# A change to a kernel

A Trainium2 kernel in raw Bass for eight cores. Each change is traced through the code before it is run; then its result is given, and at the end why.

## The inputs

From the reference program:

~~~python
kernel_name = 'mk_sandwich_d1_jaxref_4096_9d2f96'
def setup_inputs(seed: int = 0):
    np.random.seed(seed)
    _w = jnp.asarray
    def _L0_attn_setup():
        import jax, jax.numpy as jnp
        import numpy as np
        B, S, HID = (1, 2048, 4096)
        H, HK, D = (32, 8, 128)
        L = D // 4
        key = jax.random.key(seed)
        ks = jax.random.split(key, 7)
        s = 0.02
        return {'hidden_states': jax.random.normal(ks[0], (B, S, HID), jnp.float32), 'Wq': jax.random.normal(ks[1], (H * D, HID), jnp.float32) * s, 'Wk_down': jax.random.normal(ks[2], (HK * L, HID), jnp.float32) * s, 'Wv_down': jax.random.normal(ks[3], (HK * L, HID), jnp.float32) * s, 'Wk_up': jax.random.normal(ks[4], (HK * D, HK * L), jnp.float32) * s, 'Wv_up': jax.random.normal(ks[5], (HK * D, HK * L), jnp.float32) * s, 'Wo': jax.random.normal(ks[6], (HID, H * D), jnp.float32) * s}
    _L0_attn_in = _L0_attn_setup()
    def _L0_ffn_setup():
        import jax, jax.numpy as jnp
        import numpy as np
        N_EXPERTS = 28
        TOP_K = 2
        RANK = 8
        LORA_ALPHA = 16
        SCALING = LORA_ALPHA / RANK
        TEMP = 1.0
        key = jax.random.key(seed)
        ks = jax.random.split(key, 5)
        B, S, D_IN, D_OUT = (4, 2048, 4096, 4096)
        x = jax.random.normal(ks[0], (B, S, D_IN), dtype=jnp.float32)
        base_W = jax.random.normal(ks[1], (D_OUT, D_IN), dtype=jnp.float32) * (1.0 / np.sqrt(D_IN))
        gate_W = jax.random.normal(ks[2], (N_EXPERTS, D_IN), dtype=jnp.float32) * (1.0 / np.sqrt(D_IN))
        lora_A = jax.random.normal(ks[3], (N_EXPERTS, RANK, D_IN), dtype=jnp.float32) * (1.0 / np.sqrt(D_IN))
        lora_B = jax.random.normal(ks[4], (N_EXPERTS, D_OUT, RANK), dtype=jnp.float32) * 0.01
        return {'x': x, 'base_W': base_W, 'gate_W': gate_W, 'lora_A': lora_A, 'lora_B': lora_B}
    _L0_ffn_in = _L0_ffn_setup()
    _d = {
        "L0_attn_hidden_states": _L0_attn_in["hidden_states"],
        "L0_attn_Wq": _L0_attn_in["Wq"],
        "L0_attn_Wk_down": _L0_attn_in["Wk_down"],
        "L0_attn_Wv_down": _L0_attn_in["Wv_down"],
        "L0_attn_Wk_up": _L0_attn_in["Wk_up"],
        "L0_attn_Wv_up": _L0_attn_in["Wv_up"],
        "L0_attn_Wo": _L0_attn_in["Wo"],
        "L0_ffn_base_W": _L0_ffn_in["base_W"],
        "L0_ffn_gate_W": _L0_ffn_in["gate_W"],
        "L0_ffn_lora_A": _L0_ffn_in["lora_A"],
        "L0_ffn_lora_B": _L0_ffn_in["lora_B"],
    }
    _x0 = _d["L0_attn_hidden_states"]
    _d["L0_attn_hidden_states"] = jax.random.normal(jax.random.fold_in(jax.random.key(seed), 1), (2, 4096, 4096), dtype=_x0.dtype)
    del _x0
    return _d
~~~

## The kernel

This version passes the check below. Parts that the changes do not touch are left out, as marked.

~~~python
import math
import numpy as np
import concourse.bass as bass
import concourse.mybir as mybir
from concourse.bass_utils import run_bass_kernel_spmd
F32 = mybir.dt.float32
BF16 = mybir.dt.bfloat16
I32 = mybir.dt.int32
AF = mybir.ActivationFunctionType
AL = mybir.AluOpType
AX = mybir.AxisListType.X
SEQ = 4096
DM = 4096
EPS = 1e-5
SCALE = 1.0 / math.sqrt(128.0)
GSCALE = 2.0
NE = 28
KB = 1024
O_A = 16512
O_B = O_A + 64 * KB
O_C = O_B + 64 * KB
O_D = O_C + 32 * KB
O_E = O_D + 32 * KB
O_ONES, O_ID, O_B32, O_QRT, O_TRI, O_THR = O_E, O_E + 256, O_E + 512, O_E + 768, O_E + 832, O_E + 896
O_NCS = O_E + 928
O_SM = O_NCS + 160
O_BST = O_SM + 512
O_WS = O_BST + 384
O_R = O_WS + 1536
class T:
    pass
def tensors(nc):
    t = T()
    ein = lambda name, shape: nc.dram_tensor(name, shape, F32, kind="ExternalInput").ap()
# ... lines 35 to 46 left out
    t.OUT = nc.dram_tensor("OUT", [1024, DM], F32, kind="ExternalOutput").ap()
    t.RMD = nc.dram_tensor("RMD", [6, 2, 512], F32, kind="Internal").ap()
    internal = lambda name, shape, dt: nc.dram_tensor(name, shape, dt, kind="Internal").ap()
# ... lines 50 to 54 left out
    A = lambda name, shape, dt, off: nc.alloc_sbuf_tensor_at(name, shape, dt, offset=off)
# ... lines 56 to 107 left out
    t.PS = [nc.alloc_psum_tensor("ps%d" % i, [128, 1024], F32) for i in range(4)]
    S = nc.alloc_semaphore
# ... lines 110 to 147 left out
    t.w_ld = [S("w_ld%d" % i) for i in range(4)]
    t.w_mm = S("w_mm")
    t.y_mm, t.y_ev = S("y_mm"), S("y_ev")
    t.xa_ld = S("xa_ld")
# ... lines 152 to 162 left out
    t.outa_st = [S("outa_st0"), S("outa_st1")]
    t.outb_st = S("outb_st")
    return t
def bank(t, b):
    return t.PS[b // 2][:, (b % 2) * 512:(b % 2 + 1) * 512]
def bank16(t, b):
    return bank(t, b).bitcast(BF16)
class Piece:
    def __init__(self, kt, q0, off, strip):
        self.kt, self.q0, self.n, self.off, self.strip = kt, q0, 512 - q0, off, strip
def half_units(half):
    units = []
    if half == 1:
        for i in range(8):
            units.append([Piece(2 * i, 0, 0, False), Piece(2 * i + 1, 0, 512, False)])
    k0 = 16 * half
    banks = [[0]] + [[i, 16 - i] for i in range(1, 8)]
    for b in range(0, 8, 2):
        unit = []
        for j in range(2):
            off = j * 512
            for k in banks[b + j]:
                unit.append(Piece(k0 + k, 32 * k, off, True))
                off += 512 - 32 * k
        units.append(unit)
    units.append([Piece(k0 + 8, 256, 0, True)])
    return units
UNITS = half_units(0) + half_units(1)
NU = len(UNITS)
NU0 = 5
ZB = {6: (0, 4), 14: (5, 12), 17: (13, 17)}
NZ = len(ZB)
NSLOT = 3
NPR = 16
LAG = 5
MASKED = [any(p.strip for p in u) for u in UNITS]
NMASK = sum(MASKED)
def zbatch(n):
    h, u = divmod(n, NU)
    return h * NZ + sum(u > hi for lo, hi in ZB.values())
def masks_to(n):
    h, u = divmod(n, NU)
    return h * NMASK + sum(MASKED[:u + 1])
def z_plan(half):
    load, out, first = [0] * 4, [], [True] * 4
    units = UNITS[:NU0] if half == 0 else UNITS[NU0:]
    for unit in units:
        mine = []
        for p in unit:
            if half == 0 and p.kt == 0:
                for g in range(4):
                    mine.append([p, g, True, False])
                first = [False] * 4
                continue
            g = min(range(4), key=lambda x: (load[x], x))
            mine.append([p, g, first[g], False])
            load[g] += p.n
            first[g] = False
        out.append(mine)
    seen = [False] * 4
    for mine in reversed(out):
        for m in reversed(mine):
            if not seen[m[1]]:
                m[3] = seen[m[1]] = True
    return out
ZPLAN = z_plan(0) + z_plan(1)
def entries():
    out = []
    pre = [("V", 0, i) for i in range(8)]
    for g in range(8):
        items = []
        if g < 7:
            items += [("K", g + 1, i) for i in range(4)]
            p = g // 2 + 1
            if p < 4:
                items += [("V", p, (g % 2) * 4 + i) for i in range(4)]
        for uu in range(4 * NU):
            h, u = g * 4 + uu // NU, uu % NU
            out.append(("S", h, u))
            if h == 0 and u < 6:
                out += [pre.pop(0) for _ in range(2 if u < 2 else 1)]
            if u in (4, 8) and items and h > 0:
                out.append(items.pop(0))
        if g == 0:
            out += items
    return out
ENT = entries()
INDEX = {e: i for i, e in enumerate(ENT)}
S_NO = {}
for _e in ENT:
    if _e[0] == "S":
        S_NO[_e] = len(S_NO)
LATE = 3
def spreads():
    out = {}
    for h in range(32):
        out[INDEX["S", h, 6] + 2] = 2 * h
        out[INDEX["S", h, 17] + 2] = 2 * h + 1
    return out
SPREAD = spreads()
def half_steps():
    out = {}
    def put(j, *what):
        out.setdefault(j, []).append(what)
    for h in range(32):
        put(INDEX["S", h, 4] + 1, "o", h, 0)
        put(INDEX["S", h, 6] + LATE, "z", h, 0)
        put(INDEX["S", h, 17] + LATE, "o", h, 1)
        put(INDEX["S", h, 17] + LATE, "z", h, 1)
        e = INDEX["S", h, 6] + 2 + LATE
        put(e, "r", h, 0, 0)
        put(e + 1, "r", h, 0, 1)
        put(e + 2, "s", h, 0)
        e = INDEX["S", h, 17] + 2 + LATE
        put(e, "r", h, 1, 0)
        put(e + 2, "r", h, 1, 1)
        put(e + 3, "s", h, 1)
    return out
STEPS = half_steps()
def pass_of(stage, half, oc):
    return stage * 16 + half * 8 + oc
TRANS = {pass_of(st, 1 - st, 1 + k): (4 * st + k) for st in range(2) for k in range(4)}
LORA = {pass_of(0, 1, 5): 0, pass_of(1, 0, 5): 1}
def weight_stream():
    out, freed, used = [], [], 0
    for p in range(32):
        stage, oc = p // 16, p % 8
        for q in range(4):
            out.append(("WO" if stage == 0 else "BW", oc * 4 + q))
            if stage == 0 and q == 3:
                freed.append(("y_mm", 4 * (p + 1)))
            else:
                used += 1
                freed.append(("w_mm", used))
            if p in LORA and q == 0:
                out += [("AG", 0), ("AG", 1)]
                used += 1
                freed += [("w_mm", used), ("h_mm", LORA[p] + 1)]
    return out, freed
STREAM, FREED = weight_stream()
FIRST = {}
for _n, _e in enumerate(STREAM):
    if _e[0] != "AG":
        FIRST[(len(FIRST) // 4, len(FIRST) % 4)] = _n
RAW = 5
SUMS = list(range(RAW)) + [32, 33, 34, 35]
SUM_NO = {k: n for n, k in enumerate(SUMS)}
def gpsimd_program(nc, t):
    g = nc.gpsimd
    g.iota(t.IOTI[:, 0:32], pattern=[[4, 32]], base=0, channel_multiplier=-1)
    g.iota(t.IOTI[:, 32:160], pattern=[[1, 128]], base=0, channel_multiplier=-1)
    g.drain()
    g.tensor_copy(t.IOTF[:], t.IOTI[:])
    g.drain().then_inc(t.iota_rdy, 1)
    for qt in range(4):
        for hd in range(2):
            g.dma_start(out=t.WQ[hd][:, qt * 1024:(qt + 1) * 1024],
                        in_=t.WQ4[hd][:, qt * 1024:(qt + 1) * 1024]).then_inc(t.wqq_ld[qt * 2 + hd], 16)
        for k in range(4):
            p = qt * 4 + k
            g.dma_start(out=t.XT[:, p * 2048:(p + 1) * 2048], in_=t.XTO[p]).then_inc(t.xt_ld[p], 16)
    def wq_released(hd):
        if hd < RAW:
            g.wait_ge(t.cw_mm, SUM_NO[hd] + 1)
        g.wait_ge(t.qm_mm, hd + 1)
    for hd in range(2, 32):
        if hd >= 3:
            wq_released(hd - 3)
        g.dma_start(out=t.WQ[hd % 3][:], in_=t.WQ4[hd]).then_inc(t.wq_ld[hd % 3], 16)
        if 6 <= hd < 30:
            n = hd - 6
            g.wait_ge(t.sq_mm, 32)
            if n >= 2:
                g.wait_ge(t.tile_st, n - 1)
            g.dma_start(out=t.XS[n % 2][:], in_=t.XB[n]).then_inc(t.xs_ld[n % 2], 16)
        if 25 <= hd < 28:
            g.dma_start(out=t.WKV[hd - 25][:], in_=t.WKVD4[hd - 25]).then_inc(t.wkv_ld[hd - 25], 16)
    wq_released(29)
    g.dma_start(out=t.WKV[3][:], in_=t.WKVD4[3]).then_inc(t.wkv_ld[3], 16)
    for n in range(24):
        if n < 7:
            g.wait_ge(t.xo_mm, n + 1)
        else:
            m = n - 7
            if m % 4 < 3:
                g.wait_ge(t.xr_mm, (m // 4) * 3 + m % 4 + 1)
            else:
                g.wait_ge(t.kv_mm, 8 + 4 * (m // 4 + 1))
        g.dma_start(out=t.XR[n % 7][:], in_=t.XTB[n]).then_inc(t.xr_ld[n % 7], 16)
        if n == 6:
            g.wait_ge(t.kv_mm, 8)
            g.dma_start(out=t.WUP[:], in_=t.WKUV[:]).then_inc(t.wup_ld, 16)
    for n in range(32):
        g.dma_start(out=t.WOC[n], in_=t.WO[n]).then_inc(t.woc_st[n // 4], 16)
    for tile in range(8):
        g.dma_start(out=t.XOC[tile], in_=t.XOWN[tile * 128:(tile + 1) * 128, :]).then_inc(t.xoc_st, 16)
    for k in range(2):
        g.dma_start(out=t.AGC[k], in_=t.AG[k]).then_inc(t.agc_st, 16)
    for oc in range(8):
        g.dma_start(out=t.BMC[oc], in_=t.BM[oc]).then_inc(t.bmc_st, 16)
    for n in range(32):
        g.dma_start(out=t.BWC[n], in_=t.BW[n]).then_inc(t.bwc_st[n // 4], 16)
    g.wait_ge(t.xoc_st, 128)
    g.wait_ge(t.z_mm, 32 * NZ)
    def residual(tile):
        if tile > 0:
            g.wait_ge(t.x1_rdy, tile)
        g.dma_start(out=t.XRA[:], in_=t.XOC[tile]).then_inc(t.xa_ld, 16)
    def reload(tile):
        if tile < 2:
            g.wait_ge(t.x1_rdy, 8)
        else:
            g.wait_ge(t.out_rdy, 2 * (tile - 1))
        g.wait_ge(t.x1_st[tile], 16)
        g.dma_start(out=t.X1R[tile % 2][:], in_=t.X1D[tile]).then_inc(t.x1_ld[tile % 2], 16)
    def store(tile):
        for hf in range(2):
            g.wait_ge(t.out_rdy, 2 * tile + hf + 1)
            g.dma_start(out=t.OUT[tile * 128:(tile + 1) * 128, hf * 2048:(hf + 1) * 2048],
                        in_=t.OSTA[hf][:]).then_inc(t.outa_st[hf], 16)
    residual(0)
    for tile in range(4):
        residual(tile + 1)
        g.wait_ge(t.x1_rdy, tile + 1)
        g.dma_start(out=t.X1D[tile], in_=t.Y[tile][:]).then_inc(t.x1_st[tile], 16)
    for tile in range(5, 8):
        residual(tile)
    reload(0)
    reload(1)
    for tile in range(4):
        store(tile)
        if tile < 2:
            reload(tile + 2)
    for hf in range(2):
        g.wait_ge(t.outa_st[hf], 64)
def tensor_program(nc, t):
    pe = nc.tensor
    def chunk_sums(k, b):
        w = t.WQ[k % 3] if k < 32 else t.WKV[k - 32]
        for m in range(8):
            grp = m % 4
            mm = pe.matmul(bank(t, b)[grp * 32:(grp + 1) * 32, :], t.ONES[:, 0:32],
                           w[:, m * 512:(m + 1) * 512], start=(m < 4), stop=(m >= 4))
        mm.then_inc(t.cw_mm, 1)
    def column_sum(k, out):
        n = SUM_NO[k]
        pe.wait_ge(t.ws_rdy, n + 1)
        ws = t.WSH[:, (n % 2) * 256:(n % 2 + 1) * 256]
        pe.matmul(out, ws[:, 0:128], t.B32[:, 0:1], start=True, stop=False)
        pe.matmul(out, ws[:, 128:256], t.B32[:, 0:1], start=False, stop=True).then_inc(t.cs_mm, 1)
    def squares(c):
        pe.wait_ge(t.sq_rdy, c + 1)
        for e in range(2):
            mm = pe.matmul(bank(t, 6 + e), t.ONES[:], t.SQ[c % 4][:, e * 512:(e + 1) * 512],
                           start=(c == 0), stop=(c == 31))
        mm.then_inc(t.sq_mm, 1)
    pe.wait_ge(t.const_rdy, 1)
    for c in range(32):
        if c % 8 == 0:
            pe.wait_ge(t.wqq_ld[c // 8 * 2], 16)
            pe.wait_ge(t.wqq_ld[c // 8 * 2 + 1], 16)
        if c % 2 == 0:
            pe.wait_ge(t.xt_ld[c // 2], 16)
        for hd in range(2):
            for e in range(2):
                mm = pe.matmul(bank(t, 2 * hd + e), t.WQ[hd][:, c * 128:(c + 1) * 128],
                               t.XT[:, c * 1024 + e * 512:c * 1024 + (e + 1) * 512],
                               start=(c == 0), stop=(c == 31))
            if c == 31:
                mm.then_inc(t.qm_mm, 1)
        for e in range(2):
            mm = pe.matmul(bank(t, 4 + e), t.ONES[:],
                           t.XT[:, c * 1024 + e * 512:c * 1024 + (e + 1) * 512],
                           start=(c == 0), stop=(c == 31))
        if c == 31:
            mm.then_inc(t.own_mm, 1)
        if c > 0:
            squares(c - 1)
    squares(31)
    def q_product(hd, c, e):
        b0 = (4, 0, 2)[(hd - 2) % 3]
        return pe.matmul(bank(t, b0 + e), t.WQ[hd % 3][:, c * 128:(c + 1) * 128],
                         t.XT[:, c * 1024 + e * 512:c * 1024 + (e + 1) * 512],
                         start=(c == 0), stop=(c == 31))
    def q_ready(hd):
        pe.wait_ge(t.wq_ld[hd % 3], 16 * (hd // 3 + (1 if hd % 3 == 2 else 0)))
    pe.wait_ge(t.mean_rd, 1)
    q_ready(2)
    for c in range(32):
        for e in range(2):
            mm = q_product(2, c, e)
        if c == 31:
            mm.then_inc(t.qm_mm, 1)
        if c == 7:
            pe.wait_ge(t.var_rd, 1)
            chunk_sums(0, 6)
            chunk_sums(1, 7)
        if c == 23:
            column_sum(0, bank(t, 6)[:, 0:1])
            column_sum(1, bank(t, 7)[:, 0:1])
    pe.wait_ge(t.q_ev, 1)
    chunk_sums(2, 6)
    pe.wait_ge(t.q_ev, 2)
    q_ready(3)
    q_ready(4)
    for c in range(32):
        for hd in (3, 4):
            for e in range(2):
                mm = q_product(hd, c, e)
            if c == 31:
                mm.then_inc(t.qm_mm, 1)
            elif hd == 4:
                mm.then_inc(t.xt_mm, 1)
        if c == 7:
            column_sum(2, bank(t, 6)[:, 0:1])
            chunk_sums(3, 7)
        if c == 28:
            column_sum(3, bank(t, 7)[:, 0:1])
    pe.wait_ge(t.q_ev, 3)
    chunk_sums(4, 6)
    for half in range(2):
        for hd in (5, 6):
            if half == 0:
                pe.wait_ge(t.q_ev, hd - 2)
                q_ready(hd)
            for c in range(half * 16, half * 16 + 16):
                if hd == 5:
                    pe.wait_ge(t.xc_rdy, c + 1)
                for e in range(2):
                    mm = q_product(hd, c, e)
                if c == 31:
                    mm.then_inc(t.qm_mm, 1)
        if half == 0:
            column_sum(4, bank(t, 6)[:, 0:1])
    for hd in range(7, 32):
        pe.wait_ge(t.q_ev, hd - 2)
        q_ready(hd)
        for c in range(32):
            for e in range(2):
                mm = q_product(hd, c, e)
            if c == 31:
                mm.then_inc(t.qm_mm, 1)
            if hd >= 28 and c == 15:
                column_sum(hd + 4, bank(t, 6 + hd % 2)[:, 0:1])
        if 27 <= hd < 31:
            cg = hd - 27
            if cg >= 2:
                pe.wait_ge(t.ncs_rd, cg - 1)
            pe.wait_ge(t.wkv_ld[cg], 16)
            chunk_sums(32 + cg, 6 + cg % 2)
    def own_down(c, e, cg):
        mm = pe.matmul(bank(t, e * 4 + cg), t.WKV[cg][:, c * 128:(c + 1) * 128],
                       t.XT[:, c * 1024 + e * 512:c * 1024 + (e + 1) * 512],
                       start=(c == 0), stop=(c == 31))
        if c == 31:
            mm.then_inc(t.kv_mm, 1)
        return mm
    pe.wait_ge(t.q_ev, 31)
    for c in range(8):
        for e in range(2):
            for cg in range(2):
                own_down(c, e, cg)
    pe.wait_ge(t.q_ev, 33)
    pe.wait_ge(t.ncs_rd, 4)
    for c in range(8):
        for e in range(2):
            for cg in range(2, 4):
                mm = own_down(c, e, cg)
        if c % 4 == 3:
            mm.then_inc(t.xo_mm, 1)
    for c in range(8, 24):
        for e in range(2):
            for cg in range(4):
                mm = own_down(c, e, cg)
        if c % 4 == 3:
            mm.then_inc(t.xo_mm, 1)
    for e in range(2):
        for c in range(24, 32):
            for cg in range(4):
                mm = own_down(c, e, cg)
            if e == 1 and c == 27:
                mm.then_inc(t.xo_mm, 1)
    def k_item(a, b, ps):
        for j2 in range(2):
            for pair in range(2):
                kc = ((2 * b + j2) * 4 + pair) * 512
                mm = pe.matmul(ps[:, j2 * 512:(j2 + 1) * 512],
                               t.WUP[:, pair * 1024 + a * 128:pair * 1024 + (a + 1) * 128],
                               t.KCV[:, kc:kc + 512], start=(pair == 0), stop=(pair == 1))
        mm.then_inc(t.k_mm, 1)
    for i in range(6):
        for c in range(32):
            n = i * 4 + c // 8
            if c % 8 == 0:
                pe.wait_ge(t.xr_ld[n % 7], 16 * (n // 7 + 1))
            for cg in range(4):
                if c == 0:
                    pe.wait_ge(t.kv_ev, i * 4 + cg + 1)
                mm = pe.matmul(bank(t, (i % 2) * 4 + cg), t.WKV[cg][:, c * 128:(c + 1) * 128],
                               t.XR[n % 7][:, (c % 8) * 512:(c % 8 + 1) * 512],
                               start=(c == 0), stop=(c == 31))
                if c == 31:
                    mm.then_inc(t.kv_mm, 1)
            if c % 8 == 7 and c < 31:
                mm.then_inc(t.xr_mm, 1)
            if i == 5 and c in (15, 19, 23, 27):
                b = (c - 15) // 4
                if b == 0:
                    pe.wait_ge(t.wup_ld, 16)
                    pe.wait_ge(t.kv_ev, 28)
                if b >= 2:
                    pe.wait_ge(t.ka_ev, b - 1)
                k_item(0, b, t.PS[b % 2])
    def k_ready(a, n):
        pe.wait_ge(t.ka_ev, a * 4 + n)
    def v_ready(p, n):
        if p == 0:
            pe.wait_ge(t.va_ev, min(n, 4))
            if n > 4:
                pe.wait_ge(t.vd_ev, n - 4)
        else:
            pe.wait_ge(t.va_ev, 4 + (p - 1) * 8 + n)
    def slot_free(j):
        if j < 2:
            pe.wait_ge(t.ka_ev, 3 + j)
            return
# ... lines 589 to 662 left out
    def spread(m):
        pe.wait_ge(t.z_cp, m + 1)
        pe.matmul(bank(t, 7), t.B32[:], t.ZS[m % 2][:], start=True, stop=True).then_inc(t.n_mm, 1)
# ... lines 666 to 673 left out
    def wload(n):
        pe.wait_ge(t.w_ld[n % 4], 16 * (n // 4 + 1))
    def transposes(tile, b0):
        pe.wait_ge(t.x1_rdy, tile + 1)
        for k in range(4):
            for c8 in range(8):
                c = k * 8 + c8
                tp = pe.transpose(bank16(t, b0 + k)[:, c8 * 128:(c8 + 1) * 128],
                                  t.Y[tile][:, c * 128:(c + 1) * 128], t.IDENT[:])
            tp.then_inc(t.tp_mm, 1)
    def lora_rows(half, n, b0):
        pe.wait_ge(t.tpa_ev, 8 * half + 8)
        pe.wait_ge(t.tpv_ev, 8 * half + 8)
        for k in range(2):
# ... lines 688 to 694 left out
            if k == 0:
                mm.then_inc(t.w_mm, 1)
        mm.then_inc(t.h_mm, 1)
    def gated_rows(half, b0):
        pe.wait_ge(t.hs_rdy, half * 4 + 4)
        for tt in range(4):
            pe.transpose(bank16(t, b0)[:, 512 + tt * 128:512 + (tt + 1) * 128],
                         t.HS[tt][:, 0:128], t.IDENT[:])
            tp = pe.transpose(bank16(t, b0 + 1)[0:96, 512 + tt * 128:512 + (tt + 1) * 128],
                              t.HS[tt][:, 128:224], t.IDENT[:])
        tp.then_inc(t.hst_mm, 1)
# ... lines 706 to 721 left out
    def others_evicted(p):
        if p <= 16:
            pe.wait_ge(t.y_ev, 4 * p)
        else:
            pe.wait_ge(t.f_ev, 4 * (p - 16))
    def product(p, c, tt):
        half = p // 8 % 2
        q = (half * 32 + c) * 512 + tt * 128
        return pe.matmul(bank(t, p % 2 * 4 + tt), t.Q[:, q:q + 128],
                         t.W[FIRST[p, c // 8] % 4][:, (c % 8) * 512:(c % 8 + 1) * 512],
                         start=(c == 0), stop=(c == 31 and p < 16))
    def lora_out(p, tt):
        half, b = p // 8 % 2, (p - 16) % 2
        if tt == 0:
            pe.wait_ge(t.bm_ld[b], 16 * ((p - 16) // 2 + 1))
        q = half * 512 + tt * 128
        pe.matmul(bank(t, p % 2 * 4 + tt), t.HST[:, q:q + 128], t.BMS[b][:, 0:512], start=False, stop=False)
        pe.matmul(bank(t, p % 2 * 4 + tt), t.HST[0:96, 1024 + q:1024 + q + 128], t.BMS[b][0:96, 512:1024],
                  start=False, stop=True).then_inc(t.f_mm, 1)
    for p in range(31):
        other = (1 - p % 2) * 4
        for c in range(32):
# ... lines 744 to 755 left out
            if c % 8 == 7 and (c < 31 or p >= 16):
                mm.then_inc(t.w_mm, 1)
            if p in TRANS and c == 8:
                others_evicted(p)
# ... lines 760 to 821 left out
    def q_banks(hd):
        b0 = hd * 2 if hd < 2 else (4, 0, 2)[(hd - 2) % 3]
        v.wait_ge(t.qm_mm, hd + 1)
        return [bank(t, b0 + e) for e in range(2)]
# ... lines 826 to 840 left out
    def q_evict(hd):
        ps = q_banks(hd)
        for e in range(2):
            op = v.tensor_tensor(qv[:, :, hd, :, e], ps[e].rearrange("p (h i) -> p h i", h=2, i=256),
                                 t.ROWN[:, e * 512:(e + 1) * 512].rearrange("p (h i) -> p h i", h=2, i=256),
                                 AL.mult)
        op.then_inc(t.q_ev, 1)
    def centre(c):
        if c < 31:
            v.wait_ge(t.xt_mm, c + 1)
        else:
            v.wait_ge(t.qm_mm, RAW)
        x = t.XT[:, c * 1024:(c + 1) * 1024]
        v.tensor_tensor(x, x, t.MROWN[:], AL.subtract).then_inc(t.xc_rdy, 1)
# ... lines 855 to 868 left out
    def tile_factors(i):
        sm = t.SM[:, i * 20:(i + 1) * 20]
        mean = sm[:, 0:8].rearrange("p (t k) -> p t k", t=4, k=2)[:, :, 0]
        v.wait_ge(t.sd4_rdy, i + 1)
        v.reciprocal(sm[:, 12:16], sm[:, 8:12])
        v.drain()
        v.tensor_tensor(sm[:, 16:20], mean, sm[:, 12:16], AL.mult)
        v.drain().then_inc(t.rm_rdy, 1)
# ... lines 877 to 953 left out
    def item_evict(j, kind, a, b):
        if kind == "V" and a == 0 and b >= 4:
            v.wait_ge(t.v_mm, b + 1)
            v.tensor_copy(t.VF[0][:, b * 1024:(b + 1) * 1024], t.PS[j % NSLOT][:, 0:1024]).then_inc(t.vd_ev, 1)
# ... lines 958 to 989 left out
    def y_statistics(p):
        half, oc = p // 8, p % 8
        for tt in range(4):
            tile = half * 4 + tt
            v.wait_ge(t.y_ev, p * 4 + tt + 1)
            v.bn_stats(t.BSTY[:, tile * 48 + oc * 6:tile * 48 + oc * 6 + 6],
                       t.Y[tile][:, oc * 512:(oc + 1) * 512])
    def f_statistics(p, tt):
        half, oc = p // 8 % 2, p % 8
        tile = half * 4 + tt
        v.wait_ge(t.f_ev, (p - 16) * 4 + tt + 1)
        v.bn_stats(t.BSTY[:, tile * 48 + oc * 6:tile * 48 + oc * 6 + 6],
                   t.F[tile][:, oc * 512:(oc + 1) * 512])
    def group(no):
        return t.SM[:, (no % 5) * 24:(no % 5) * 24 + 24]
    def aggregate(no, tiles):
        sm = group(no)
        v.drain()
        for k, tile in enumerate(tiles):
            v.bn_aggr(sm[:, k * 2:k * 2 + 2], t.BSTY[:, tile * 48:(tile + 1) * 48])
        v.drain()
        n = len(tiles)
        return sm, sm[:, 0:2 * n].rearrange("p (t k) -> p t k", t=n, k=2)[:, :, 1]
    def shift(no, n):
        sm = group(no)
        v.wait_ge(t.ls_rdy, no + 1)
        v.reciprocal(sm[:, 16:16 + n], sm[:, 12:12 + n])
        v.drain()
        mean = sm[:, 0:2 * n].rearrange("p (t k) -> p t k", t=n, k=2)[:, :, 0]
        v.scalar_tensor_tensor(sm[:, 20:20 + n], mean, -1.0, sm[:, 16:16 + n], AL.mult, AL.mult)
        v.drain()
        return sm[:, 20:20 + n]
    def y_norm_factors(no, half):
        sm, var = aggregate(no, range(half * 4, half * 4 + 4))
        v.tensor_single_scalar(sm[:, 8:12], var, EPS, AL.add).then_inc(t.lv_rdy, 1)
        bias = shift(no, 4)
        if half == 0:
            v.wait_ge(t.mx_ld, 32)
        v.tensor_tensor(bias, bias, t.MX8[:, half * 4:half * 4 + 4], AL.subtract).then_inc(t.lr_rdy, 1)
    def add_residual(tile):
        v.wait_ge(t.yn_rdy, tile + 1)
        v.wait_ge(t.xa_ld, 16 * (tile + 1))
        for hf in range(2):
            cols = slice(hf * 2048, (hf + 1) * 2048)
            op = v.tensor_tensor(t.Y[tile][:, cols], t.Y[tile][:, cols], t.XRA[:, cols], AL.add)
        op.then_inc(t.x1_rdy, 1)
# ... lines 1036 to 1048 left out
    def x1_scale(no, half):
        v.wait_ge(t.ls_rdy, no + 1)
        v.reciprocal(t.R8[:, half * 4:half * 4 + 4], group(no)[:, 12:16])
    def ut_evict(tile, b0):
        half, tt = tile // 4, tile % 4
        ut = t.Q[:].rearrange("p (h c q) -> p h c q", h=2, c=32, q=512)
        for k in (1, 3):
            v.wait_ge(t.tp_mm, tile * 4 + k + 1)
            v.tensor_copy(ut[:, half, k * 8:(k + 1) * 8, tt * 128:(tt + 1) * 128],
                          bank16(t, b0 + k).rearrange("p (c q) -> p c q", c=8, q=128)).then_inc(t.tpv_ev, 1)
# ... lines 1059 to 1096 left out
    def inside(p):
        other = (1 - p % 2) * 4
        if p in TRANS:
            ut_evict(TRANS[p], other)
            if TRANS[p] % 4 == 0:
                x1_scale(1 + 2 * (p // 16), p // 16)
        if p in LORA:
            gate(LORA[p], other)
    def f_norm_factors(no, tiles):
        sm, var = aggregate(no, tiles)
        n = len(tiles)
        v.tensor_tensor(sm[:, 8:8 + n], var, t.VE8[:, tiles[0]:tiles[0] + n], AL.add).then_inc(t.lv_rdy, 1)
    def f_norm_shift(no, tiles):
        bias = shift(no, len(tiles))
        v.tensor_tensor(bias, bias, t.MX8[:, tiles[0]:tiles[0] + len(tiles)], AL.add).then_inc(t.lr_rdy, 1)
# ... lines 1112 to 1200 left out
    def y_evict(p):
        half, oc = p // 8, p % 8
        for tt in range(4):
            s.wait_ge(t.y_mm, p * 4 + tt + 1)
            s.activation(t.Y[half * 4 + tt][:, oc * 512:(oc + 1) * 512], bank(t, p % 2 * 4 + tt),
                         AF.Identity).then_inc(t.y_ev, 1)
    def f_evict(p, tt):
        half, oc = p // 8 % 2, p % 8
        tile = half * 4 + tt
        s.wait_ge(t.f_mm, (p - 16) * 4 + tt + 1)
        if p == 16:
            s.wait_ge(t.x1_st[tile], 16)
        s.activation(t.F[tile][:, oc * 512:(oc + 1) * 512], bank(t, p % 2 * 4 + tt), AF.Identity
                     ).then_inc(t.f_ev, 1)
    def group(no):
        return t.SM[:, (no % 5) * 24:(no % 5) * 24 + 24]
    def sd(no, n):
        sm = group(no)
        s.wait_ge(t.lv_rdy, no + 1)
        s.activation(sm[:, 12:12 + n], sm[:, 8:8 + n], AF.Sqrt).then_inc(t.ls_rdy, 1)
    def y_norm(no, tile):
        sm, k = group(no), tile % 4
        s.wait_ge(t.lr_rdy, 1 + tile // 4)
        s.activation(t.Y[tile][:], t.Y[tile][:], AF.Identity, bias=sm[:, 20 + k:21 + k],
                     scale=sm[:, 16 + k:17 + k]).then_inc(t.yn_rdy, 1)
    def f_norm(no, tile):
        sm, k = group(no), tile % 4 if tile < 4 else 0
        s.wait_ge(t.lr_rdy, 3 if tile < 4 else tile)
        for hf in range(2):
            cols = slice(hf * 2048, (hf + 1) * 2048)
            s.activation(t.F[tile][:, cols], t.F[tile][:, cols], AF.Identity, bias=sm[:, 20 + k:21 + k],
                         scale=sm[:, 16 + k:17 + k]).then_inc(t.fn_rdy, 1)
    def ut_evict(tile, b0):
        half, tt = tile // 4, tile % 4
        ut = t.Q[:].rearrange("p (h c q) -> p h c q", h=2, c=32, q=512)
        for k in (0, 2):
            s.wait_ge(t.tp_mm, tile * 4 + k + 1)
            s.activation(ut[:, half, k * 8:(k + 1) * 8, tt * 128:(tt + 1) * 128],
                         bank16(t, b0 + k).rearrange("p (c q) -> p c q", c=8, q=128), AF.Identity
                         ).then_inc(t.tpa_ev, 1)
    def inside(p):
        other = (1 - p % 2) * 4
        if p in TRANS:
            ut_evict(TRANS[p], other)
            if TRANS[p] % 4 == 0:
                sd(1 + 2 * (p // 16), 4)
        if p in LORA:
            s.wait_ge(t.gx_rdy, LORA[p] + 1)
            s.activation(t.EX[:], t.EX[:], AF.Exp).then_inc(t.ge_rdy, 1)
# ... lines 1250 to 1274 left out
def sync_program(nc, t):
# ... lines 1276 to 1294 left out
    def freed(n):
        kind, count = FREED[n]
        if kind == "y_mm":
            sp.wait_ge(t.y_mm, count)
        elif kind == "h_mm":
            sp.wait_ge(t.h_mm, count)
        else:
            sp.wait_ge(t.w_mm, count)
    def lora_b(k):
        if k == 0:
            sp.wait_ge(t.bmc_st, 128)
            sp.wait_ge(t.on_rdy, 64)
        if k >= 2:
            sp.wait_ge(t.f_mm, 4 * (k - 1))
        sp.dma_start(out=t.BMS[k % 2][:], in_=t.BMC[k % 8]).then_inc(t.bm_ld[k % 2], 16)
# ... lines 1310 to 1334 left out
def build(nc):
    t = tensors(nc)
    gpsimd_program(nc, t)
    tensor_program(nc, t)
    vector_program(nc, t)
    scalar_program(nc, t)
    sync_program(nc, t)
def _weights(inputs):
# ... lines 1343 to 1346 left out
    C = np.ascontiguousarray
# ... lines 1348 to 1352 left out
    AG = C(ag.reshape(2, 16, 128, 252).transpose(0, 2, 1, 3).reshape(2, 128, 16 * 252))
    bm = np.zeros((256, DM), np.float32)
    bm[0:224, :] = lB.transpose(1, 0, 2).reshape(DM, 224).T
    BM = C(bm.reshape(2, 128, 8, 512).transpose(2, 1, 0, 3).reshape(8, 128, 1024))
    return dict(WKVD4=WKVD4, WQ4=WQ4, WO=moving(Wo), BW=moving(bW), AG=AG, BM=BM)
def _up_weights(inputs, j):
    out = []
    for k in ("L0_attn_Wk_up", "L0_attn_Wv_up"):
        w = np.asarray(inputs[k], np.float32).T.reshape(4, 64, 1024)
        w = w[[(j + u) % 4 for u in range(4)]]
        out.append(w.reshape(2, 128, 1024))
    return np.ascontiguousarray(np.stack(out).transpose(2, 0, 1, 3).reshape(128, 4096))
def _tokens(xb, j):
    C = np.ascontiguousarray
# ... lines 1367 to 1394 left out
~~~

## The check

Each version is built for the chip and then run in the instruction-level simulator with its race detector on. The run must end, and the outputs must be finite and agree with the reference within bounds. A version can fail by a data race, a semaphore race, a deadlock, NaN or inf, wrong values, a read of memory that it has not written, or a refusal by the build. The simulator fills memory that was never written with NaN and refuses most reads of bytes that still belong to an earlier tile.

## Change 1, to the kernel above

~~~diff
--- before.py
+++ after.py
@@ -360,8 +360,10 @@
         g.dma_start(out=t.AGC[k], in_=t.AG[k]).then_inc(t.agc_st, 16)
     for oc in range(8):
         g.dma_start(out=t.BMC[oc], in_=t.BM[oc]).then_inc(t.bmc_st, 16)
-    for n in range(32):
+    def copy_bw(n):
         g.dma_start(out=t.BWC[n], in_=t.BW[n]).then_inc(t.bwc_st[n // 4], 16)
+    for n in range(16):
+        copy_bw(n)
     g.wait_ge(t.xoc_st, 128)
     g.wait_ge(t.z_mm, 32 * NZ)
     def residual(tile):
@@ -381,10 +383,16 @@
             g.dma_start(out=t.OUT[tile * 128:(tile + 1) * 128, hf * 2048:(hf + 1) * 2048],
                         in_=t.OSTA[hf][:]).then_inc(t.outa_st[hf], 16)
     residual(0)
+    for n in range(16, 24):
+        g.wait_ge(t.w_mm, 3 * (n - 16) + 1)
+        copy_bw(n)
     for tile in range(4):
         residual(tile + 1)
         g.wait_ge(t.x1_rdy, tile + 1)
         g.dma_start(out=t.X1D[tile], in_=t.Y[tile][:]).then_inc(t.x1_st[tile], 16)
+    for n in range(24, 32):
+        g.wait_ge(t.w_mm, 3 * (n - 16) + 1)
+        copy_bw(n)
     for tile in range(5, 8):
         residual(tile)
     reload(0)
~~~

### Trace

1. Hunk by hunk.
 - Hunk 1 turns the `for n in range(32)` BWC copy loop into `copy_bw(n)` and issues only n = 0..15 at the old place. It touches DRAM `t.BWC[0..15]` and `bwc_st[0..3]`.
 - Hunk 2a, after `residual(0)`, issues n = 16..23, each behind a Pool wait on `w_mm` at `3*(n-16)+1`. It touches `BWC[16..23]` and `bwc_st[4..5]`.
 - Hunk 2b, after the four-tile loop, issues n = 24..31 behind the same formula. It touches `BWC[24..31]` and `bwc_st[6..7]`.

2. Are all 32 rows still copied once? The ranges 0..15, 16..23 and 24..31 partition 0..31. Each `bwc_st[k]` still gets four increments of 16, final 64. `copy_bw` is defined in the same function before both later uses. Source and destination are the same whole DRAM rows as before, so nothing new reaches an engine or an address.

3. Which values does `w_mm` reach, and when? In `tensor_program`, `if c % 8 == 7 and (c < 31 or p >= 16): mm.then_inc(t.w_mm, 1)` gives 3 per pass for p < 16. `LORA` has key `pass_of(0, 1, 5)` = 13, and `lora_rows` adds one there. Totals: 24 after pass 7, 39 after pass 12, 43 after pass 13, 46 after pass 14, 49 after pass 15. `weight_stream` counts the same: 3 per stage-0 pass, plus one for the first AG.

4. Hunk 2a waits: n = 16 gives 1 (pass 0, c = 7), n = 20 gives 13 (pass 4, c = 7), n = 23 gives 22 (pass 7, c = 7). Can passes 0..7 need anything Pool issues later? Their weights are WOC rows, all issued before this point on Pool. `others_evicted` needs `y_ev` from ScalarE, driven by `y_mm`. The first pass in `TRANS` is `pass_of(0, 1, 1)` = 9, whose `transposes(0, ...)` wait `x1_rdy` 1. Nothing printed before pass 9 needs `residual(1)`, so 22 is reachable.

5. Does delaying `residual(1)` close a cycle? `residual(0)` is issued ahead of the new waits. `residual(1)` itself waits `x1_rdy` 1, which needs `yn_rdy` 1, and the half-0 normalisation aggregates all eight oc columns, so pass 7 must have been evicted. That comes after `w_mm` 22. The new waits are therefore already met by the time the old wait could pass.

6. Hunk 2b waits: n = 24 gives 25 (pass 8, c = 7), n = 28 gives 37 (pass 12, c = 7), n = 31 gives 46 (pass 14, c = 23). Before them Pool has issued `residual(1)` to `residual(4)` and X1D stores 0..3. Passes 9..12 wait `x1_rdy` 1..4, all satisfied from XRA loads 0..3. Pass 13 needs the transposed tiles and AGC, whose copies were issued long before.

7. Could passes 8..14 need `residual(5)`? That one waits `x1_rdy` 5, meaning tile 4, which belongs to half 1. Its statistics include oc = 7 of half 1, that is pass 15, later than the 46 of pass 14. So holding `residual(5)` behind 46 blocks nothing on which 46 depends.

8. Who reads the late rows? `STREAM` for p = 16..19 uses BW rows 0..15; p = 20 begins row 16, and p = 22 begins row 24. Stage 1 starts after pass 15. The sync loads and their `bwc_st` waits are in lines left out. A stream-order wait on each group of four would meet 64 in every case: rows 16..23 are issued by pass 7 and rows 24..31 by pass 14, and none of those passes consumes a BW row. The four W slots run at most a few entries ahead, so a read of BW rows during pass 15 reaches only rows 0..3.

9. Is there a semaphore race? `w_mm` is raised only by TensorE in the printed lines, by ones, and matmuls complete in program order according to the Trainium skill's TensorE page. A second waiter clears nothing. Each `bwc_st[k]` counts several DMAs in flight, and the skill's DMA page warns that partial counts then identify no particular transfer; the full 64 is the total of all four, so it does mean every one landed.

10. Do the neighbours on Pool still hold? `g.wait_ge(t.xoc_st, 128)` and the `z_mm` wait remain ahead of `residual(0)`. Stores, reloads and the closing `outa_st` waits keep their order. XRA reuse stays behind `x1_rdy`; X1D reads stay behind `x1_st`. No SBUF or PSUM space changes.

11. Weighing: no printed dependence runs from Pool's later work back to the awaited counts, and the last target, 46, lies below 49. The riskiest new access is the late copy of `BWC[24..31]`; it is closed by the `bwc_st[6..7]` counts for its reader and by `w_mm` 46 arriving in pass 14. The residual doubt is the unprinted placement of the sync waits. The forecast is a pass.

Verdict before the run: it passes the check (chance of passing: 91 in 100).

### Result

The version passed the check. It also gave the right result on a Trainium2 chip.

## Why change 1 passed

A near version deadlocked:

~~~text
DeadlockException: Deadlock detected!
simulate(): machine quiescent with 5 timeline(s) still parked — deadlock:
  Core 0: DVE waits for PL, PL waits for PE, PE waits for DVE.
  Core 0: DVE is stuck at I-19742 (EventSemaphore, just before kernel.py:1042): xa_ld (Sem218) is 80 and must be >= 96. PL I-491 (DMACopy, kernel.py:372) would add 16, but comes 3 instructions after I-488, where PL is stuck; 2 more instructions would add to it.
  Core 0: PL is stuck at I-488 (EventSemaphore, just before kernel.py:364): w_mm (Sem215) is 57 and must be >= 61. PE I-14660 (Matmult, kernel.py:738) would add 1, but comes 41 instructions after I-14619, where PE is stuck; 52 more instructions would add to it.
[cut]
~~~

From that version to this one:

~~~diff
--- before.py
+++ after.py
@@ -385,5 +385,5 @@
     residual(0)
     for n in range(16, 24):
-        g.wait_ge(t.w_mm, 4 * (n - 16) + 1)
+        g.wait_ge(t.w_mm, 3 * (n - 16) + 1)
         copy_bw(n)
     for tile in range(4):
@@ -392,5 +392,5 @@
         g.dma_start(out=t.X1D[tile], in_=t.Y[tile][:]).then_inc(t.x1_st[tile], 16)
     for n in range(24, 32):
-        g.wait_ge(t.w_mm, 4 * (n - 16) + 1)
+        g.wait_ge(t.w_mm, 3 * (n - 16) + 1)
         copy_bw(n)
     for tile in range(5, 8):
~~~

The most exposed place is the second new block. Pool issues `residual(5)` only after the `w_mm` waits for n = 24..31. Pool runs its stream in order, so the last target must be reachable without XRA load 5.

By the printed increments, `w_mm` is 43 after pass 13, 49 after pass 15 and 57 after pass 17. `3 * (n - 16) + 1` ends at 46, which is pass 14, c = 23. Tile 5 belongs to half 1, whose statistics include pass 15, so nothing up to 46 needs its residual.

The near version's `4 * (n - 16) + 1` ends at 61, the close of pass 18. Its message shows Pool parked at 61 with `w_mm` at 57. DVE wants `xa_ld` 96 and has 80, five loads. The missing load is I-491, three instructions after Pool's wait I-488: the BWC copy, the `x1_rdy` wait, then `residual(5)`.

PE waits for DVE, which closes the cycle. The part of the message printed here does not name PE's semaphore. A count of 57 puts PE before c = 7 of pass 18, so it is likely waiting for DVE to evict tile 4's transposes; that wait is in left-out lines. The deciding rule comes from the code: a Pool wait must not need a count that depends on a later Pool instruction.

The trace in hindsight. The forecast was right. Step 7 decided it: 46 falls in pass 14, and tile 5 needs pass 15. Steps 3, 4 and 6 recount correctly: 24, 39, 43, 46 and 49 for the totals, and 22, 37 and 46 for the targets. Step 8 rests on left-out sync waits, as it says, and step 11 leans on them again for `bwc_st[6..7]`. The simulator pass settles that doubt for the simulator, and the right result on the chip agrees with it.

To carry over. When copies on an in-order queue are held behind another engine's counter, work out the pass in which the last target is reached, and check that nothing up to that pass needs an instruction issued later on the same queue.
